# A change to a kernel

A Trainium2 kernel in raw Bass. Each change is traced through the code before it is run; then its result is given, and at the end why.

## The inputs

From the reference program:

~~~python
kernel_name = 'mk_adaln_d2_jaxref_r4_12a803'
~~~

The reference program's inputs, by name, type and shape:

~~~text
L0_attn_x: float32 [4, 1024, 256]
L0_attn_Wq: float32 [256, 256]
L0_attn_bq: float32 [256]
L0_attn_Wk: float32 [256, 256]
L0_attn_bk: float32 [256]
L0_attn_Wv: float32 [256, 256]
L0_attn_bv: float32 [256]
L0_attn_Wo: float32 [256, 256]
L0_attn_bo: float32 [256]
L0_ffn_Wg: float32 [256, 256]
L0_ffn_bg: float32 [256]
L0_ffn_We: float32 [8, 256, 256]
L0_ffn_be: float32 [8, 256]
L0_c: float32 [4, 256]
L0_wmod: float32 [256, 1536]
L1_attn_W_qkv: float32 [256, 3072]
L1_attn_b_qkv: float32 [3072]
L1_attn_W_out: float32 [1024, 256]
L1_attn_b_out: float32 [256]
L1_ffn_ln1_w: float32 [256]
L1_ffn_c_attn_w: float32 [256, 768]
L1_ffn_c_proj_w: float32 [256, 256]
L1_ffn_ln2_w: float32 [256]
L1_ffn_router_w: float32 [256, 8]
L1_ffn_w1: float32 [256, 4096]
L1_ffn_w2: float32 [4096, 256]
L1_c: float32 [4, 256]
L1_wmod: float32 [256, 1536]
~~~

## The kernel

This version passes the check below. Parts that the changes do not touch are left out, as marked.

~~~python
from contextlib import ExitStack
import concourse.bass as bass
from concourse import mybir
F32 = mybir.dt.float32
BF16 = mybir.dt.bfloat16
U32 = mybir.dt.uint32
ALU = mybir.AluOpType
ACT = mybir.ActivationFunctionType
AX = mybir.AxisListType.X
P = 128
B = 4
N = 1024
D = 256
NT = N // P
KC = D // P
EPS = 1e-5
TOPK = 32
E = 8
F = 512
FC = F // P
NEG_REPLACED = -3.0e38
class Attn:
    def __init__(self, name, slot, head, topk, bias, mask):
        self.name, self.slot, self.topk, self.bias = name, slot, topk, bias
        self.hg = P // slot
        self.groups = 16 // self.hg
        self.scale = float(head) ** -0.5
        self.mask = mask
        self.narrow = head == 16
        self.units = NT * self.hg
        self.pairs = self.units // 2
        self.order = (0, 2, 4, 6, 7, 5, 3, 1) if topk or slot == 64 else tuple(range(NT))
        self.chunks = [(i // 4 + 1) for i in self.order for _ in range(self.hg)]
        self.chunk_at = [sum(self.chunks[:u]) for u in range(self.units + 1)]
    def unit(self, u):
        return self.order[u // self.hg], u % self.hg
    def unit_of(self, i, j):
        return self.order.index(i) * self.hg + j
    def seconds(self, u):
        return sum(c == 2 for c in self.chunks[:u])
    def units_before(self, u, back, first):
        n = u - back + 1
        return max(n, 0) if first else n
    def chunks_before(self, u, back, first):
        n = self.units_before(u, back, first)
        return self.chunk_at[n] if n >= 0 else self.chunk_at[n + self.units] - self.chunk_at[-1]
    def each_group(self, eng, b, group, tail):
        with eng.Fori(0, 1) as g:
            group(g, b * self.groups + g, True)
        with eng.Fori(1, self.groups) as g:
            group(g, b * self.groups + g, False)
        tail(self.groups - 1, b * self.groups + (self.groups - 1))
A0 = Attn("a0", 32, 16, True, True, 0)
A1 = Attn("a1", 64, 64, False, True, 1)
A2 = Attn("a2", 32, 16, False, False, 0)
LNS = ["n0", "n1", "n2", "n3", "n4", "n5"]
class Chain:
    def __init__(self, eng, sem):
        self.eng, self.sem, self.n = eng, sem, 0
    def mark(self, ins):
        ins.then_inc(self.sem, 1)
        self.n += 1
        return self.n
    def need(self, n):
        self.eng.wait_ge(self.sem, n)
    def restart(self):
        self.eng.wait_ge(self.sem, self.n)
        self.eng.sem_clear(self.sem)
        self.n = 0
def build(nc, x, ct, wmod, wqkv, bqk, bv, wo, bo, ffn_wg, ffn_bg, ffn_we, ffn_be, ln_w, router_w, w1, w2, out):
    ctx = ExitStack()
    with ctx:
        def sb(name, shape, dt=F32):
            return ctx.enter_context(nc.sbuf_tensor(name, shape, dt))
        def ps(name, shape, dt=F32):
            return ctx.enter_context(nc.psum_tensor(name, shape, dt))
        def sem(name):
            return ctx.enter_context(nc.semaphore(name))
        mod_dram = nc.dram_tensor("mod_rows", (B, 2, 6, D), F32, kind="Internal").ap()
        pA = [ps(f"pA{i}", [P, N]) for i in range(2)]
        pT = [ps(f"pT{i}", [P, 512]) for i in range(2)]
        pO = ps("pO", [P, N])
        ident = sb("ident", [P, P])
        identm = sb("identm", [P, P], BF16)
        tri = sb("tri", [P, 2, P], BF16)
        iota8 = sb("iota8", [P, E])
        mhalf = sb("mhalf", [P, NT])
# ... lines 88 to 95 left out
        X = sb("X", [P, NT, D])
        Z = sb("Z", [P, NT, D])
# ... lines 98 to 107 left out
        bv_bc = sb("bv_bc", [P, P])
# ... lines 109 to 121 left out
        oall_w = stack[:, 1, :, :].rearrange("p h n -> p (h n)").bitcast(F32).rearrange("p (g n) -> p g n", g=8)
        ssb = sb("ssb", [P, 4, N])
        work = sb("work", [P, 2, N])
        pr = sb("pr", [P, 4, N])
        prT = sb("prT", [P, 4, N])
        keep = sb("keep", [P, 2, N], BF16)
# ... lines 128 to 131 left out
        vals = sb("vals", [P, 4, TOPK])
        nmax = sb("nmax", [P, 4])
        rsum = sb("rsum", [P, 32])
        rinv = sb("rinv", [P, 32])
# ... lines 136 to 151 left out
        H = [pr[:, 2 * i:2 * i + 2, :].rearrange("p a (f n) -> p (a f) n", n=512) for i in range(2)]
# ... lines 153 to 184 left out
        only = {"narrow": ("wn", "pn", "fn", "hn", "rn", "st", "vn", "vw", "vg"), "wide": ("w", "eqk", "ev"),
                "topk": ("cp", "th", "k", "p", "rs"), "plain": (), "bias": ("bs",)}
        at = {}
        for a in (A0, A1, A2):
            without = only["wide" if a.narrow else "narrow"] + (() if a.topk else only["topk"])\
                + (() if a.bias else only["bias"])
            at[a.name] = {k: sem(f"{a.name}_{k}") for k in (
# ... lines 192 to 223 left out
                "x",
            ) if k not in without}
        f0 = {k: sem(f"f0_{k}") for k in (
            "w",
# ... lines 228 to 250 left out
        N_WLD = 16 * 9
        TERMS = ((0, 0), (0, 1), (1, 0), (0, 2), (2, 0), (1, 1))
        KROWS = 16 * len(TERMS)
# ... lines 254 to 256 left out
        def _(sp):
# ... lines 258 to 277 left out
            def group_weights(a, g):
                s = at[a.name]
                sp.dma_start(wq, gw_d[a.name][bass.ds(g, 1)].rearrange("a p k n -> (a p) k n"))\
                  .then_inc(s["w"], 16)
                if a.bias:
                    sp.dma_start(bqk_sb[:, :], bqk[1][bass.ds(g, 1)].rearrange("a p n -> (a p) n"))\
                      .then_inc(s["w"], 16)
                    sp.dma_start(bv_bc[:, :], bv[1][bass.ds(g, 1)].partition_broadcast(P)
                                 .rearrange("p a n -> p (a n)")).then_inc(s["w"], 16)
            with sp.Fori(0, B) as b:
                sp.wait_ge(s_out, b * 16)
                sp.dma_start(X[:, :, :], x[bass.ds(b, 1)].rearrange("a (t p) d -> p (a t) d", p=P))\
                  .then_inc(s_bld, 16)
                sp.dma_start(fmr[0:24, :], mod_dram[bass.ds(b, 1)]
                             .rearrange("a l j (c p) -> (a l j c) p", p=P)).then_inc(s_bld, 16)
                for i, (l, j) in enumerate(((0, 2), (0, 5), (1, 2), (1, 3), (1, 4), (1, 5))):
                    sp.dma_start(bc[:, i, :], mod_dram[bass.ds(b, 1), l, j, :].partition_broadcast(P)
                                 .rearrange("p a n -> p (a n)")).then_inc(s_bld, 16)
                prev = None
                for n, a in enumerate((A0, A1, A2)):
                    if prev is not None:
                        sp.wait_ge(at[prev.name]["y"], b * NT + NT)
                    sp.dma_start(wo_sb[:, 0:a.groups, :], wo[n]).then_inc(at[a.name]["wo"], 16)
                    if a.narrow:
                        s = at[a.name]
                        sp.dma_start(wqn, wqkv[n]).then_inc(s["wn"], 16)
                        for c in range(KC):
                            for part_no in range(3):
                                if part_no < 2:
                                    sp.wait_ge(s["hn"], b * 8 + 4 * c + 2 * part_no + 2)
                                else:
                                    sp.wait_ge(s["rn"], b * 8 + 4 * c + 4)
                                for side in range(2):
                                    q = 2 * c + side
                                    src = lowp[:, q, :] if part_no == 2 else part[:, 2 * q + part_no, :]
                                    for t, term in enumerate(TERMS):
                                        if term[side] == part_no:
                                            sp.dma_start(stack[16 * t:16 * t + 16, side, 8 * c:8 * c + 8, :],
                                                         src).then_inc(s["st"], 16)
                    else:
                        group_weights(a, 0)
                        with sp.Fori(0, a.groups - 1) as g:
                            sp.wait_ge(at[a.name]["s"], (b * a.groups + g) * a.units + 1)
                            group_weights(a, g + 1)
                    if a is A0:
                        sp.wait_ge(at["a0"]["y"], b * NT + NT)
                        sp.dma_start(we, ffn_we).then_inc(f0["w"], 16)
                    prev = a
                sp.wait_ge(at["a2"]["y"], b * NT + NT)
                def expert(par, e):
                    sp.dma_start(w1_sb[par], w1[bass.ds(e, 1)].rearrange("a p k n -> (a p) k n"))\
                      .then_inc(m1["w%d" % par], 16)
                    sp.dma_start(w2_sb[par], w2[bass.ds(e, 1)].rearrange("a p k n -> (a p) k n"))\
                      .then_inc(m1["w%d" % par], 16)
                expert(0, 0)
                with sp.Fori(0, E // 2 - 1) as ep:
                    it = b * (E // 2) + ep
                    sp.wait_ge(m1["y"], it * 2 * NT)
                    expert(1, ep * 2 + 1)
                    sp.wait_ge(m1["y"], it * 2 * NT + NT)
                    expert(0, ep * 2 + 2)
                sp.wait_ge(m1["y"], (b * (E // 2) + E // 2 - 1) * 2 * NT)
                expert(1, E - 1)
                sp.wait_ge(s_fin, b + 1)
                sp.dma_start(out[bass.ds(b, 1)].rearrange("a (t p) d -> p (a t) d", p=P), X[:, :, :])\
                  .then_inc(s_out, 16)
            sp.wait_ge(s_out, B * 16)
        @block.gpsimd
        def _(pool):
            c = Chain(pool, s_const)
            c.mark(pool.memset(ident[:, :], 0.0))
            c.mark(pool.memset(identm[:, :], 0.0))
            c.mark(pool.memset(tri[:, :, :], 0.0))
            c.mark(pool.memset(mhalf[:, :], -0.5))
            c.mark(pool.memset(fmr[:, :], 0.0))
            c.mark(pool.memset(ones2[:, :], 1.0))
            c.mark(pool.iota(iota8[:, :], pattern=[[1, E]], base=0, channel_multiplier=0,
                             allow_small_or_imprecise_dtypes=True))
            c.need(c.n)
            c.mark(pool.affine_select(out=ident[:, :], in_=ident[:, :], compare_op=ALU.not_equal, fill=1.0,
                                      base=0, pattern=[[-1, P]], channel_multiplier=1))
            c.mark(pool.affine_select(out=identm[:, :], in_=identm[:, :], compare_op=ALU.not_equal, fill=80.0,
                                      base=0, pattern=[[-1, P]], channel_multiplier=1))
            for m, value in ((0, -(2.0 ** 90)), (1, -125.0)):
                c.mark(pool.affine_select(out=tri[:, m, :], in_=tri[:, m, :], compare_op=ALU.is_ge, fill=value,
                                          base=0, pattern=[[-1, P]], channel_multiplier=1))
            def norm(n, b):
                for h in range(2):
                    pool.wait_ge(ln[n]["var"], b * 2 + h + 1)
                    pool.tensor_tensor(rstd[:, 4 * h:4 * h + 4], ve[:, 4 * h:4 * h + 4], mhalf[:, 0:4], ALU.pow)\
                        .then_inc(ln[n]["rs"], 1)
            def narrow(a, b):
                s = at[a.name]
                U = a.units
                steps = 1 + (a.pairs if a.topk else 0)
                def group(g, it, first):
                    carried = [0]
                    def carrier():
                        pool.wait_ge(s["vw"], it * steps + carried[0])
                        pool.tensor_tensor(thr[:, :], ones2[:, :], ones2[:, :], ALU.mult).then_inc(s["vw"], 1)
                        carried[0] += 1
                    def values():
                        pool.wait_ge(s["vn"], b * 4 + 4)
                        pool.wait_ge(s["pv"], it * a.pairs)
                        carrier()
                        pool.tensor_copy(vs[:, :, :], vall[:, bass.ds(g, 1), :, :].rearrange("p a t d -> p (a t) d"))\
                            .then_inc(s["vg"], 1)
                    def select(p):
# ... lines 386 to 390 left out
                        for u in us:
                            pool.tensor_scalar(keep[:, u % 2, 0:w], ssb[:, u % 4, 0:w],
                                               vals[:, u % 4, TOPK - 1:TOPK], None, ALU.is_ge)\
                                .then_inc(s["k"], 1)
                        for u in us:
                            pool.wait_ge(s["k"], it * U + u + 1)
                            pool.wait_ge(s["e"], it * U + u + 1)
                            pool.tensor_tensor(pr[:, u % 4, 0:w], keep[:, u % 2, 0:w], pr[:, u % 4, 0:w],
                                               ALU.mult).then_inc(s["p"], 1)
                    if not a.topk:
                        values()
                        return
# ... lines 403 to 407 left out
            with pool.Fori(0, B) as b:
                norm("n0", b)
                narrow(A0, b)
                norm("n1", b)
                pool.memset(qm, 0.0).then_inc(s_qz, 1)
                for n in LNS[2:5]:
                    norm(n, b)
                narrow(A2, b)
                norm("n5", b)
        N_CONST = 11
        @block.scalar
        def _(act):
            chain = Chain(act, ac)
            act.wait_ge(s_mld, 48)
            act.activation(csig[:, :, :, :], ctile[:, :, :, :], ACT.Exp, scale=-1.0).then_inc(s_cexp, 1)
            act.wait_ge(s_wld, N_WLD)
            def norm(n, b, scale, shift):
                s = ln[n]
                for idx in range(4):
                    half, c = idx // 2, idx % 2
                    act.wait_ge(s["tr"], b * 4 + idx + 1)
                    act.activation(hT[:, c, half * 512:half * 512 + 512], pT[idx % 2][:, :], ACT.Identity,
                                   scale=scale[:, c:c + 1],
                                   bias=shift[:, c:c + 1] if shift is not None else 0.0).then_inc(s["ev"], 1)
            def project_narrow(a, b):
                s = at[a.name]
                if a.bias:
                    act.mul(bq_n[:, :], bqk_n[:, 0, :], a.scale).then_inc(s["bs"], 1)
                    act.wait_ge(s["bs"], b + 1)
                for c in range(KC):
                    for x in range(2):
                        q = 2 * c + x
                        act.wait_ge(s["pn"], b * 4 + q + 1)
                        bias = (bq_n if x == 0 else bqk_n[:, 1, :])[:, c:c + 1] if a.bias else 0.0
                        act.activation(full[:, q, :], pA[x][:, :], ACT.Identity, scale=a.scale if x == 0 else 1.0,
                                       bias=bias).then_inc(s["fn"], 1)
                    for x in range(2):
                        q = 2 * c + x
                        act.wait_ge(s["fn"], b * 4 + q + 1)
                        act.activation(part[:, 4 * c + 2 * x, :], full[:, q, :], ACT.Copy).then_inc(s["hn"], 1)
                    for x in range(2):
                        q = 2 * c + x
                        act.wait_ge(s["rn"], b * 8 + 4 * c + x + 1)
                        act.activation(part[:, 4 * c + 2 * x + 1, :], full[:, q, :], ACT.Copy).then_inc(s["hn"], 1)
            def attention(a, b):
                s = at[a.name]
                U, CH = a.units, a.chunk_at[-1]
                nw = 48 if a.bias else 16
                if a.narrow:
                    project_narrow(a, b)
                def row_sum(u, it, first):
                    w = (a.unit(u)[0] + 1) * P
                    act.wait_ge(s["p"], it * U + u + 1)
                    act.wait_ge(s["rs"], it * U + a.units_before(u, 2, first))
                    act.activation(junk[:, u % 2, 0:w], pr[:, u % 4, 0:w], ACT.Copy,
                                   accum_out=rsum[:, u:u + 1]).then_inc(s["rs"], 1)
                def out_of_psum(u, it, c0, first):
                    i, j = a.unit(u)
                    for c in range(c0, a.chunks[u]):
                        q = a.chunk_at[u] + c
                        w = min(i + 1 - 4 * c, 4) * P
                        act.wait_ge(s["t"], it * CH + q + 1)
                        act.wait_ge(s["pv"], it * a.pairs + (max(u // 2 - 1, 0) if first else u // 2 - 1))
                        act.activation(prT[:, u % 4, c * 512:c * 512 + w], pT[q % 2][:, 0:w], ACT.Copy)\
                           .then_inc(s["te"] if c == 0 else s["te2"], 1)
                def inverse(it):
                    act.wait_ge(s["bc"], it + 1)
                    act.wait_ge(s["o"], it)
                    for h in range(2):
                        act.activation(rbc[:, h * 512:h * 512 + 512], pT[h][:, :], ACT.Copy).then_inc(s["be"], 1)
                def group(g, it, first):
                    if not a.narrow:
                        act.wait_ge(s["w"], it * nw + nw)
                        act.mul(bq_s[:, :], bqk_sb[:, 0:1], a.scale).then_inc(s["bs"], 1)
                        act.wait_ge(s["bs"], it + 1)
                        act.wait_ge(s_qz, b + 1)
                        act.wait_ge(s["pj"], it * 3 + 1)
                        for j in range(a.hg):
                            sl = slice(j * a.slot, (j + 1) * a.slot)
                            act.activation(qm[sl, j, :], pA[0][sl, :], ACT.Identity, scale=a.scale,
                                           bias=bq_s[sl, :]).then_inc(s["eqk"], 1)
                        act.wait_ge(s["pj"], it * 3 + 2)
                        act.activation(kT, pA[1][:, :], ACT.Identity, bias=bqk_sb[:, 1:2])\
                           .then_inc(s["eqk"], 1)
                        if not first:
                            inverse(it - 1)
                    def copy(u):
                        w = (a.unit(u)[0] + 1) * P
                        act.wait_ge(s["s"], it * U + u + 1)
                        act.wait_ge(s["p"], it * U + a.units_before(u, 4, first))
                        act.activation(ssb[:, u % 4, 0:w], pA[u % 2][:, 0:w], ACT.Copy).then_inc(s["cp"], 1)
                    def exp_topk(u):
                        w = (a.unit(u)[0] + 1) * P
                        act.wait_ge(s["mx"], it * a.pairs + u // 2 + 1)
                        act.wait_ge(s["rs"], it * U + a.units_before(u, 4, first))
                        act.wait_ge(s["t"], it * CH + a.chunks_before(u, 4, first))
                        act.activation(pr[:, u % 4, 0:w], ssb[:, u % 4, 0:w], ACT.Exp,
                                       bias=nmax[:, u % 4:u % 4 + 1]).then_inc(s["e"], 1)
                    def exp_plain(u):
                        w = (a.unit(u)[0] + 1) * P
                        if u == 0:
                            act.wait_ge(s["ri"], it)
                        act.wait_ge(s["s"], it * U + u + 1)
                        act.wait_ge(s["mx"], it * U + u + 1)
                        act.wait_ge(s["t"], it * CH + a.chunks_before(u, 4, first))
                        act.activation(pr[:, u % 4, 0:w], pA[u % 2][:, 0:w], ACT.Exp,
                                       bias=nmax[:, u % 4:u % 4 + 1],
                                       accum_out=rsum[:, u:u + 1]).then_inc(s["e"], 1)
                    if a.topk:
                        copy(0)
                        copy(1)
                        for p in range(a.pairs):
                            for u in (2 * p, 2 * p + 1):
                                exp_topk(u)
                            for u in (2 * p + 2, 2 * p + 3):
                                if u < U:
                                    copy(u)
                            if p == 0 and not first:
                                end(it - 1)
                            if p == 1 and not first:
                                act.wait_ge(s["ri"], it)
                            if p >= 1:
                                for u in (2 * p - 2, 2 * p - 1):
                                    row_sum(u, it, first)
                                if p == 1 and not first:
                                    inverse(it - 1)
                                for u in (2 * p - 2, 2 * p - 1):
                                    out_of_psum(u, it, 0, first)
                    else:
                        for u in range(U):
                            exp_plain(u)
                            if a.narrow and u == 1 and not first:
                                inverse(it - 1)
                            if u >= 1:
                                out_of_psum(u - 1, it, 1, first)
                        out_of_psum(U - 1, it, 1, first)
                def end(it):
                    for u in (U - 2, U - 1):
                        row_sum(u, it, False)
                    for u in (U - 2, U - 1):
                        out_of_psum(u, it, 0, False)
                def tail(g, it):
                    if a.topk:
                        end(it)
                    inverse(it)
                a.each_group(act, b, group, tail)
            with act.Fori(0, B) as b:
                act.wait_ge(s_fmt, b + 1)
                act.activation(fm[:, :, :, :].rearrange("p l j c -> p (l j c)"), pT[0][:, 0:24], ACT.Copy)\
                   .then_inc(s_fm, 1)
                act.wait_ge(s_fm, b + 1)
# ... lines 559 to 562 left out
                for t in range(NT):
                    act.activation(lg[:, t, :], lg[:, t, :], ACT.Exp, bias=gsm[:, t, 0:1],
                                   accum_out=gsm[:, t, 1:2]).then_inc(f0["se"], 1)
                norm("n2", b, fm[:, 1, 1, :], fm[:, 1, 0, :])
# ... lines 567 to 570 left out
                act.wait_ge(m1["df"], b + 1)
                act.activation(gsm[:, :, 1], gsm[:, :, 0], ACT.Exp).then_inc(m1["e1"], 1)
                with act.Fori(0, E // 2) as ep:
                    it = b * (E // 2) + ep
                    for par in range(2):
                        for half in range(2):
                            for f in range(FC):
                                q = (par * 2 + half) * FC + f
                                act.wait_ge(m1["h"], it * 4 * FC + q + 1)
                                act.wait_ge(m1["y"], it * 2 * NT + max((par * 2 + half - 1) * 4, 0))
                                act.activation(H[half][:, f, :], pA[q // 2 % 2][:, q % 2 * 512:q % 2 * 512 + 512],
                                               ACT.Gelu).then_inc(m1["ge"], 1)
        @block.tensor
        def _(pe):
            pe.wait_ge(s_const, N_CONST)
            pe.wait_ge(s_csil, 1)
            for l in range(2):
                if l:
                    pe.wait_ge(s_mrow, 1)
                for c in range(3):
                    for k in range(KC):
                        mm = pe.matmul(pA[c // 2][0:B, c % 2 * 512:c % 2 * 512 + 512], csig[:, l, k, :],
                                       wm_sb[l][:, k, c * 512:c * 512 + 512], start=(k == 0), stop=(k == KC - 1))
                mm.then_inc(s_mmm, 1)
            pe.wait_ge(s_wld, N_WLD)
            def norm(n, b):
                s = ln[n]
                for idx in range(4):
                    half, c = idx // 2, idx % 2
                    if c == 0:
                        pe.wait_ge(s["xn"], b * NT + 4 * half + 4)
                    if idx >= 2:
                        pe.wait_ge(s["ev"], b * 4 + idx - 1)
                    for t in range(4):
                        mm = pe.transpose(pT[idx % 2][:, t * P:t * P + P],
                                          xn[:, 4 * half + t, c * P:c * P + P], ident[:, :])
                    mm.then_inc(s["tr"], 1)
            def project_narrow(a, b, n):
                s = at[a.name]
                pe.wait_ge(ln[n]["ev"], b * 4 + 4)
                pe.wait_ge(s["wn"], b * 16 + 16)
                for c in range(KC):
                    for x in range(2):
                        if c:
                            pe.wait_ge(s["fn"], b * 4 + x + 1)
                        for h in range(2):
                            for k in range(KC):
                                mm = pe.matmul(pA[x][:, h * 512:h * 512 + 512],
                                               wqn[:, k, x * D + c * P:x * D + c * P + P],
                                               hT[:, k, h * 512:h * 512 + 512],
# ... lines 621 to 623 left out
                for t in range(NT):
                    if t >= 4:
                        pe.wait_ge(s["vn"], b * 4 + t // 2 - 1)
                    for k in range(KC):
                        mm = pe.matmul(pA[t // 2 % 2][:, t % 2 * 512:t % 2 * 512 + 512], hT[:, k, t * P:t * P + P],
                                       wqn[:, k, 2 * D:2 * D + 4 * P], start=(k == 0), stop=(k == KC - 1))
                    mm.then_inc(s["pj"], 1)
            def attention(a, b, n):
                s = at[a.name]
                U, CH = a.units, a.chunk_at[-1]
                nw = 48 if a.bias else 16
                done = s["cp"] if a.topk else s["e"]
                U2 = a.seconds(U)
                def free(q, it):
                    if q < 0:
                        pe.wait_ge(s["te"], it * U)
                        pe.wait_ge(s["te2"], it * U2)
                        pe.wait_ge(s["o"], it)
                        return
                    u = next(u for u in range(U) if a.chunk_at[u + 1] > q)
                    if q == a.chunk_at[u]:
                        pe.wait_ge(s["te"], it * U + u + 1)
                    else:
                        pe.wait_ge(s["te2"], it * U2 + a.seconds(u + 1))
                def turn(u, it):
                    i, j = a.unit(u)
                    pe.wait_ge(s["p"] if a.topk else s["e"], it * U + u + 1)
                    for c in range(a.chunks[u]):
                        q = a.chunk_at[u] + c
                        free(q - 2, it)
                        for kb in range(4 * c, min(4 * c + 4, i + 1)):
                            mm = pe.transpose(pT[q % 2][:, kb % 4 * P:kb % 4 * P + P],
                                              pr[:, u % 4, kb * P:kb * P + P], ident[:, :])
                        mm.then_inc(s["t"], 1)
                def values(p, it, halves=(0, 1)):
# ... lines 659 to 663 left out
                    if p == 0:
                        pe.wait_ge(s["o"], it)
                        if a.narrow:
                            pe.wait_ge(s["vg"], it + 1)
                    for kb in range(0 if 0 in halves else mid, i + 1 if 1 in halves else mid):
# ... lines 669 to 676 left out
                def broadcast(it):
                    pe.wait_ge(s["te"], it * U + U)
                    pe.wait_ge(s["te2"], it * U2 + U2)
                    pe.wait_ge(s["ri"], it + 1)
                    for i in range(NT):
                        for j in range(a.hg):
                            sl = slice(j * a.slot, (j + 1) * a.slot)
                            u = a.unit_of(i, j)
                            mm = pe.matmul(pT[i // 4][sl, i % 4 * P:i % 4 * P + P],
                                           rinv[:, u:u + 1].to_broadcast([P, a.slot]), ident[:, :],
                                           start=True, stop=True)
                    mm.then_inc(s["bc"], 1)
                def tail_turns(it):
                    if a.topk:
                        turn(U - 2, it)
                        turn(U - 1, it)
                        values(a.pairs - 2, it)
                def tail_end(it):
                    values(a.pairs - 1, it)
                    broadcast(it)
                def group(g, it, first):
                    if first and a.narrow:
                        pe.wait_ge(s["vn"], b * 4 + 4)
                        pe.wait_ge(s["st"], (b + 1) * 16 * 2 * KC * len(TERMS))
                    elif first:
                        pe.wait_ge(ln[n]["ev"], b * 4 + 4)
                    if not a.narrow:
                        pe.wait_ge(done, it * U)
                        pe.wait_ge(s["w"], it * nw + nw)
                        for w in range(2):
                            for h in range(2):
                                for k in range(KC):
                                    mm = pe.matmul(pA[w][:, h * 512:h * 512 + 512], wq[:, k, w * P:w * P + P],
                                                   hT[:, k, h * 512:h * 512 + 512],
                                                   start=(k == 0), stop=(k == KC - 1))
                            mm.then_inc(s["pj"], 1)
                        if not first:
                            tail_turns(it - 1)
                            tail_end(it - 1)
                        pe.wait_ge(s["eqk"], it * (a.hg + 1) + a.hg)
                        for t in range(NT):
                            for k in range(KC):
                                mm = pe.matmul(pA[0][:, t * P:t * P + P], hT[:, k, t * P:t * P + P],
                                               wq[:, k, 2 * P:3 * P], start=(k == 0), stop=(k == KC - 1))
                        mm.then_inc(s["pj"], 1)
                        pe.wait_ge(s["eqk"], it * (a.hg + 1) + a.hg + 1)
                        pe.wait_ge(s["ev"], it + 1)
                    def scores(u):
                        i, j = a.unit(u)
                        pe.wait_ge(done, it * U + a.units_before(u, 2, first or not a.narrow))
                        w = (i + 1) * P
                        for lo in range(0, w, 512):
                            hi = min(lo + 512, w)
                            if a.narrow:
                                h = g * a.hg + j
                                q = stack[0:KROWS, 0, bass.ds(h, 1), i * P:i * P + P].rearrange("p a n -> p (a n)")
                                k = stack[0:KROWS, 1, bass.ds(h, 1), lo:hi].rearrange("p a n -> p (a n)")
                            else:
                                q, k = qm[:, j, i * P:i * P + P], kT[:, lo:hi]
                            mm = pe.matmul(pA[u % 2][:, lo:hi], q, k, start=True, stop=(hi < w))
                        mm = pe.matmul(pA[u % 2][:, w - P:w], identm[:, :], tri[:, a.mask, :],
                                       start=False, stop=True)
                        mm.then_inc(s["s"], 1)
                    for u in range(2):
                        scores(u)
                    if a.narrow and not a.topk and not first:
                        tail_turns(it - 1)
                        tail_end(it - 1)
                    for p in range(a.pairs):
                        for u in (2 * p, 2 * p + 1):
                            if u + 2 < U:
                                scores(u + 2)
                            if not a.topk:
                                turn(u, it)
                                if p:
                                    values(p - 1, it, (u % 2,))
                        if a.topk:
                            if p == 0 and not first:
                                tail_turns(it - 1)
                            if p == 1 and not first:
                                tail_end(it - 1)
                            if p >= 1:
                                turn(2 * p - 2, it)
                                turn(2 * p - 1, it)
                            if p >= 2:
                                values(p - 2, it)
                def tail(g, it):
                    tail_turns(it)
                    tail_end(it)
                if a.narrow:
                    project_narrow(a, b, n)
                a.each_group(pe, b, group, tail)
                pe.wait_ge(s["o"], b * a.groups + a.groups)
                pe.wait_ge(s["wo"], b * 16 + 16)
                pe.wait_ge(s["te"], (b * a.groups + a.groups) * U)
                pe.wait_ge(s["te2"], (b * a.groups + a.groups) * a.seconds(U))
                oall = oall_n if a.narrow else oall_w
                for t in range(NT):
                    if t >= 2:
                        pe.wait_ge(s["x"], b * NT + t - 1)
                    for g in range(a.groups):
                        mm = pe.matmul(pT[t % 2][:, 0:D], oall[:, g, t * P:t * P + P], wo_sb[:, g, :],
                                       start=(g == 0), stop=(g == a.groups - 1))
                    mm.then_inc(s["y"], 1)
            with pe.Fori(0, B) as b:
# ... lines 782 to 786 left out
                norm("n1", b)
                pe.wait_ge(ln["n1"]["ev"], b * 4 + 4)
                for t in range(NT):
                    if t >= 2:
# ... lines 791 to 796 left out
                def experts(t):
                    for half in range(2):
                        if t >= 1:
                            pe.wait_ge(f0["yc"], b * 2 * NT + 2 * t + half - 1)
                        for e2 in range(2):
                            e = 4 * half + 2 * e2
                            for k in range(KC):
                                mm = pe.matmul(pA[half][:, e2 * 512:e2 * 512 + 512], hT[:, k, t * P:t * P + P],
                                               we[:, k, e:e + 2, :], start=(k == 0), stop=(k == KC - 1))
                        mm.then_inc(f0["y"], 1)
# ... lines 807 to 812 left out
                for t in range(NT):
                    if t >= 2:
                        pe.wait_ge(f0["x"], b * NT + t - 1)
                    pe.matmul(pT[t % 2][:, 0:D], gT[:, t * P:t * P + P], be[:, :], start=True, stop=True)\
                      .then_inc(f0["yb"], 1)
                    if t:
# ... lines 819 to 823 left out
                norm("n5", b)
                pe.wait_ge(ln["n5"]["ev"], b * 4 + 4)
                for t in range(NT):
                    for k in range(KC):
# ... lines 828 to 830 left out
                with pe.Fori(0, E // 2) as ep:
                    it = b * (E // 2) + ep
                    def hidden(r):
# ... lines 834 to 836 left out
                        for f in range(FC):
                            q = r * FC + f
                            pe.wait_ge(m1["ge"], it * 4 * FC + max(q - 3, 0))
                            for k in range(KC):
                                mm = pe.matmul(pA[q // 2 % 2][:, q % 2 * 512:q % 2 * 512 + 512],
                                               w1_sb[par][:, k, f * P:f * P + P],
                                               hT[:, k, half * 512:half * 512 + 512],
                                               start=(k == 0), stop=(k == KC - 1))
                            mm.then_inc(m1["h"], 1)
                    def down(r):
                        par, half = r // 2, r % 2
                        if r == 0:
                            pe.wait_ge(m1["df"], b + 1)
                        pe.wait_ge(m1["ge"], it * 4 * FC + (r + 1) * FC)
                        for t in range(4):
                            q = r * 4 + t
                            pe.wait_ge(m1["z"], it * 2 * NT + max(q - 1, 0))
                            for f in range(FC):
                                mm = pe.matmul(pT[q % 2][:, 0:D], H[half][:, f, t * P:t * P + P],
                                               w2_sb[par][:, f, :], start=(f == 0), stop=(f == FC - 1))
                            mm.then_inc(m1["y"], 1)
# ... lines 858 to 863 left out
        def _(v):
# ... lines 865 to 896 left out
            def stats(t, src):
                ch.need(ch.mark(v.bn_stats(st[:, t, :], src[:, t, :])))
                ch.mark(v.bn_aggr(mv[:, t, :], st[:, t, :]))
            def variance(n, h):
                ch.need(ch.n)
                v.tensor_scalar(ve[:, 4 * h:4 * h + 4], mv[:, 4 * h:4 * h + 4, 1], EPS, None, ALU.add)\
                 .then_inc(ln[n]["var"], 1)
            def normal(n, b, src, h):
                v.wait_ge(ln[n]["rs"], b * 2 + h + 1)
                for t in range(4 * h, 4 * h + 4):
                    v.tensor_scalar(xn[:, t, :], src[:, t, :], mv[:, t, 0:1], rstd[:, t:t + 1],
                                    ALU.subtract, ALU.mult).then_inc(ln[n]["xn"], 1)
            def norm(n, b, src):
                for h in range(2):
                    at0 = ch.n
                    for t in range(4):
                        ch.mark(v.bn_stats(st[:, 4 * h + t, :], src[:, 4 * h + t, :]))
                    for t in range(4):
                        ch.need(at0 + t + 1)
                        ch.mark(v.bn_aggr(mv[:, 4 * h + t, :], st[:, 4 * h + t, :]))
                    variance(n, h)
                for h in range(2):
                    normal(n, b, src, h)
            def norm_on_the_way(n, t, added, b, src):
                if t:
                    v.wait_ge(added, b * NT + t)
                    stats(t - 1, src)
                    if t == 4:
                        variance(n, 0)
            def norm_end(n, added, b, src):
                normal(n, b, src, 0)
                v.wait_ge(added, b * NT + NT)
                stats(NT - 1, src)
                variance(n, 1)
                normal(n, b, src, 1)
            def attention(a, b):
                s = at[a.name]
                U, CH = a.units, a.chunk_at[-1]
                nw = 48 if a.bias else 16
                if a.narrow:
                    for c in range(KC):
                        for x in range(2):
# ... lines 939 to 947 left out
                    for t2 in range(4):
                        v.wait_ge(s["pj"], b * NT + 2 * t2 + 2)
                        psv = pA[t2 % 2][:, :].rearrange("p (t g d) -> p g t d", t=2, d=P)
                        if a.bias:
                            v.tensor_tensor(vall[:, :, 2 * t2:2 * t2 + 2, :], psv,
# ... lines 953 to 957 left out
                ch.restart()
                oall = oall_n if a.narrow else oall_w
                def inverse(it):
                    v.wait_ge(s["rs"] if a.topk else s["e"], it * U + U)
                    v.reciprocal(rinv[:, 0:U], rsum[:, 0:U]).then_inc(s["ri"], 1)
                def normalise(g, it):
                    v.wait_ge(s["pv"], it * a.pairs + a.pairs)
                    v.wait_ge(s["be"], it * 2 + 2)
                    v.tensor_tensor(oall[:, bass.ds(g, 1), :].rearrange("p a n -> p (a n)"), pO[:, :], rbc[:, :],
                                    ALU.mult).then_inc(s["o"], 1)
                def tail(g, it):
                    inverse(it)
                    normalise(g, it)
                def group(g, it, first):
                    def select(p):
# ... lines 973 to 976 left out
                        if p:
                            ch.need(ch.n)
                        v.wait_ge(s["k"], it * U + a.units_before(us[0], 3, first))
                        v.wait_ge(s["cp"], it * U + us[0] + 2)
                        ch.mark(v.memset(step[:, :], 0.0))
                        for u in us:
                            last[u] = ch.mark(v.max(vals[:, u % 4, 0:8], ssb[:, u % 4, 0:w]))
                        ch.need(last[us[1]])
                        v.wait_ge(s["e"], it * U + a.units_before(us[0], 3, first))
                        c = us[0] % 4
                        v.tensor_scalar(nmax[:, c:c + 2], vals[:, c:c + 2, 0], -1.0, None, ALU.mult)\
                         .then_inc(s["mx"], 1)
                        for r in range(TOPK // 8 - 1):
                            for u in us:
                                ch.need(last[u])
                                src = ssb[:, u % 4, 0:w] if r == 0 else work[:, u % 2, 0:w]
                                last[u] = ch.mark(v.match_replace(
                                    out=work[:, u % 2, 0:w], in_to_replace=vals[:, u % 4, 8 * r:8 * r + 8],
                                    in_values=src, imm_value=NEG_REPLACED))
                            for u in us:
                                ch.need(last[u])
                                m = v.max(vals[:, u % 4, 8 * r + 8:8 * r + 16], work[:, u % 2, 0:w])
                                if r < TOPK // 8 - 2:
                                    last[u] = ch.mark(m)
                                else:
                                    m.then_inc(s["th"], 1)
                    def rowmax(u):
                        w = (a.unit(u)[0] + 1) * P
                        v.wait_ge(s["s"], it * U + u + 1)
                        v.wait_ge(s["e"], it * U + a.units_before(u, 4, first))
                        v.tensor_reduce(nmax[:, u % 4:u % 4 + 1], pA[u % 2][:, 0:w], AX, ALU.max,
                                        negate=True).then_inc(s["mx"], 1)
                    def out_of_psum(u):
                        w = min(a.unit(u)[0] + 1, 4) * P
                        q = a.chunk_at[u]
                        v.wait_ge(s["t"], it * CH + q + 1)
                        v.wait_ge(s["pv"], it * a.pairs + (max(u // 2 - 1, 0) if first else u // 2 - 1))
                        v.tensor_copy(prT[:, u % 4, 0:w], pT[q % 2][:, 0:w]).then_inc(s["te"], 1)
                    if a.topk:
                        for p in range(a.pairs):
                            select(p)
                            if p == 1 and not first:
                                inverse(it - 1)
                            if p == 2 and not first:
                                normalise(g - 1, it - 1)
                        ch.restart()
                        return
                    if not a.narrow:
                        if not first:
                            tail(g - 1, it - 1)
                        v.wait_ge(s["w"], it * nw + nw)
                        v.wait_ge(s["pj"], it * 3 + 3)
                        psv = pA[0][:, :].rearrange("p (t n) -> p t n", n=P)
                        v.tensor_tensor(vs[:, :, :], psv, bv_bc[:, :].unsqueeze(1).to_broadcast([P, NT, P]),
                                        ALU.add).then_inc(s["ev"], 1)
                    rowmax(0)
                    if a.narrow and not first:
                        inverse(it - 1)
                    rowmax(1)
                    if a.narrow and not first:
                        normalise(g - 1, it - 1)
                    for u in range(U):
# ... lines 1039 to 1042 left out
            def project(a, b, dst, bias, gate_row, n_next):
                s = at[a.name]
                for t in range(NT):
                    norm_on_the_way(n_next, t, s["x"], b, dst)
                    v.wait_ge(s["y"], b * NT + t + 1)
                    y = pT[t % 2][:, 0:D]
                    if bias is not None:
                        n = ch.mark(v.tensor_tensor(tmp[t % 2], y, bias, ALU.add))
                        ch.need(n)
# ... lines 1052 to 1056 left out
            with v.Fori(0, B) as b:
# ... lines 1058 to 1067 left out
                for t in range(NT):
                    ch.mark(v.max(v8[:, t, :], lg[:, t, :]))
                for t in range(NT):
                    ch.need(second + t + 1)
# ... lines 1072 to 1089 left out
                for t in range(NT):
                    norm_on_the_way("n2", t, f0["x"], b, X)
                    made = [0, 0]
                    for e in range(E):
                        c = e % 2
                        src = pA[e // 4][:, e % 4 * D:e % 4 * D + D]
                        if e % 4 == 0:
                            v.wait_ge(f0["y"], b * 2 * NT + 2 * t + e // 4 + 1)
# ... lines 1098 to 1163 left out
                with v.Fori(0, E // 2) as ep:
                    it = b * (E // 2) + ep
                    for q in range(2 * NT):
                        par, t = q // NT, q % NT
                        v.wait_ge(m1["y"], it * 2 * NT + q + 1)
                        v.wait_ge(m1["z"], it * 2 * NT + max(q - NT + 1, 0))
                        v.scalar_tensor_tensor(out=Z[:, t, :], in0=pT[q % 2][:, 0:D],
                                               scalar=gate[:, t, bass.ds(ep * 2 + par, 1)], in1=Z[:, t, :],
# ... lines 1172 to 1181 left out
_INS = ["x", "ct", "wmod0", "wmod1", "wqkv0", "wqkv1", "wqkv2", "bqk0", "bqk1", "bv0", "bv1", "wo0", "wo1", "wo2",
        "bo0", "bo1", "ffn_wg", "ffn_bg", "ffn_we", "ffn_be", "ln_w", "router_w", "w1", "w2"]
def kernel(**inp):
# ... lines 1185 to 1187 left out
    def slots(w, slot):
        w = np.asarray(w)
        d = w.shape[-1] // 16
        w = w.reshape(w.shape[:-1] + (16, d))
        if d < slot:
            pad = np.zeros(w.shape[:-1] + (slot - d,), w.dtype)
            w = np.concatenate([w, pad], axis=-1)
        return w.reshape(w.shape[:-2] + (16 * slot // P, P))
    def group(wq, wk, wv, slot):
        ws = [slots(w, slot).reshape(KC, P, -1, P).transpose(2, 1, 0, 3) for w in (wq, wk, wv)]
        return np.ascontiguousarray(np.concatenate(ws, axis=3))
    def spread(w):
        w = np.asarray(w)
        return w.reshape(w.shape[:-1] + (KC, 8, 16)).swapaxes(-1, -2).reshape(w.shape)
    def narrow(wq, wk, wv):
        wq, wk = spread(wq), spread(wk)
        w = np.concatenate([wq, wk, slots(wv, 32).reshape(D, 4 * P)], axis=1)
        return np.ascontiguousarray(w.reshape(KC, P, N).transpose(1, 0, 2))
    def out_weights(w, slot):
        return np.ascontiguousarray(slots(np.asarray(w).T, slot).transpose(2, 1, 0))
# ... lines 1208 to 1236 left out
    for name in _INS:
        arrays[f"in_{name}"] = np.ascontiguousarray(arr[name])
        ap[name] = nc.dram_tensor(f"in_{name}", arr[name].shape, F32, kind="ExternalInput").ap()
    out = nc.dram_tensor("out_0", (B, N, D), F32, kind="ExternalOutput").ap()
# ... lines 1241 to 1247 left out
~~~

## The check

Each version is built for the chip and then run in the instruction-level simulator with its race detector on. The run must end, and the outputs must be finite and agree with the reference within bounds. A version can fail by a data race, a semaphore race, a deadlock, NaN or inf, wrong values, a read of memory that it has not written, or a refusal by the build. The simulator fills memory that was never written with NaN and refuses most reads of bytes that still belong to an earlier tile. The race detector takes semaphore waits and drains, with what follows from them, as order. Queue order serves between TensorE's matmuls and transposes, except in the row-tile case below; on another engine it does not order a compute instruction's write after an earlier compute instruction's read, whatever the distance. It also counts as data races, when nothing orders them, two engines on one PSUM bank and 32-partition quadrant, reads included; two matmuls from different row tiles of one tiling mode into one bank and quadrant; and two Pool instructions in which different Q7 cores both read or both write the same 16 partitions, the cores being counted from each operand's start partition. A wait on an engine's compute instruction covers its earlier compute instructions. Most reads of SBUF or PSUM bytes last written under another tensor's name are refused, padding included.

## Change 1, to the kernel above

~~~diff
--- before.py
+++ after.py
@@ -29,6 +29,7 @@
         self.narrow = head == 16
         self.units = NT * self.hg
         self.pairs = self.units // 2
+        self.even = 0 if self.narrow else 1
         self.order = (0, 2, 4, 6, 7, 5, 3, 1) if topk or slot == 64 else tuple(range(NT))
         self.chunks = [(i // 4 + 1) for i in self.order for _ in range(self.hg)]
         self.chunk_at = [sum(self.chunks[:u]) for u in range(self.units + 1)]
@@ -495,7 +496,7 @@
                         w = (a.unit(u)[0] + 1) * P
                         act.wait_ge(s["s"], it * U + u + 1)
                         act.wait_ge(s["p"], it * U + a.units_before(u, 4, first))
-                        act.activation(ssb[:, u % 4, 0:w], pA[u % 2][:, 0:w], ACT.Copy).then_inc(s["cp"], 1)
+                        act.activation(ssb[:, u % 4, 0:w], pA[(u + a.even) % 2][:, 0:w], ACT.Copy).then_inc(s["cp"], 1)
                     def exp_topk(u):
                         w = (a.unit(u)[0] + 1) * P
                         act.wait_ge(s["mx"], it * a.pairs + u // 2 + 1)
@@ -510,7 +511,7 @@
                         act.wait_ge(s["s"], it * U + u + 1)
                         act.wait_ge(s["mx"], it * U + u + 1)
                         act.wait_ge(s["t"], it * CH + a.chunks_before(u, 4, first))
-                        act.activation(pr[:, u % 4, 0:w], pA[u % 2][:, 0:w], ACT.Exp,
+                        act.activation(pr[:, u % 4, 0:w], pA[(u + a.even) % 2][:, 0:w], ACT.Exp,
                                        bias=nmax[:, u % 4:u % 4 + 1],
                                        accum_out=rsum[:, u:u + 1]).then_inc(s["e"], 1)
                     if a.topk:
@@ -720,7 +721,6 @@
                                                wq[:, k, 2 * P:3 * P], start=(k == 0), stop=(k == KC - 1))
                         mm.then_inc(s["pj"], 1)
                         pe.wait_ge(s["eqk"], it * (a.hg + 1) + a.hg + 1)
-                        pe.wait_ge(s["ev"], it + 1)
                     def scores(u):
                         i, j = a.unit(u)
                         pe.wait_ge(done, it * U + a.units_before(u, 2, first or not a.narrow))
@@ -733,11 +733,13 @@
                                 k = stack[0:KROWS, 1, bass.ds(h, 1), lo:hi].rearrange("p a n -> p (a n)")
                             else:
                                 q, k = qm[:, j, i * P:i * P + P], kT[:, lo:hi]
-                            mm = pe.matmul(pA[u % 2][:, lo:hi], q, k, start=True, stop=(hi < w))
-                        mm = pe.matmul(pA[u % 2][:, w - P:w], identm[:, :], tri[:, a.mask, :],
+                            mm = pe.matmul(pA[(u + a.even) % 2][:, lo:hi], q, k, start=True, stop=(hi < w))
+                        mm = pe.matmul(pA[(u + a.even) % 2][:, w - P:w], identm[:, :], tri[:, a.mask, :],
                                        start=False, stop=True)
                         mm.then_inc(s["s"], 1)
                     for u in range(2):
+                        if u and not a.narrow:
+                            pe.wait_ge(s["ev"], it + 1)
                         scores(u)
                     if a.narrow and not a.topk and not first:
                         tail_turns(it - 1)
@@ -1004,7 +1006,7 @@
                         w = (a.unit(u)[0] + 1) * P
                         v.wait_ge(s["s"], it * U + u + 1)
                         v.wait_ge(s["e"], it * U + a.units_before(u, 4, first))
-                        v.tensor_reduce(nmax[:, u % 4:u % 4 + 1], pA[u % 2][:, 0:w], AX, ALU.max,
+                        v.tensor_reduce(nmax[:, u % 4:u % 4 + 1], pA[(u + a.even) % 2][:, 0:w], AX, ALU.max,
                                         negate=True).then_inc(s["mx"], 1)
                     def out_of_psum(u):
                         w = min(a.unit(u)[0] + 1, 4) * P
~~~

### Trace

1. The diff, in order.
 - `Attn`: new `self.even`, 0 for narrow A0 and A2, 1 for wide A1.
 - ACT `copy(u)`: reads `pA[(u + a.even) % 2]`; writes `ssb`, increments `s["cp"]`.
 - ACT `exp_plain(u)`: the same index change; writes `pr` and `rsum`, increments `s["e"]`.
 - PE `group`: the wait `pe.wait_ge(s["ev"], it + 1)` before the scores is removed.
 - PE `scores(u)`: the two writes go to `pA[(u + a.even) % 2]`; increments `s["s"]`.
 - PE start loop: `s["ev"]` is waited for only before `scores(1)` on the wide path.
 - DVE `rowmax(u)`: reads `pA[(u + a.even) % 2]`, writes `nmax`, increments `s["mx"]`.

2. `even` is set after `self.narrow`, so the name exists. A0 and A2 have head 16 and give 0, so every index is unchanged there. The removed wait stood under `if not a.narrow:`, and the new one has `not a.narrow`. The narrow paths are unchanged. `copy` runs only under `a.topk`, which is A0, so that hunk has no effect.

3. A1 values: slot 64, hg = 2, groups = 8, U = 16, pairs = 8, nw = 48. Unit 0 is now in `pA[1]`, unit 1 in `pA[0]`, unit 2 in `pA[1]`, unit 15 in `pA[0]`. Writer `scores`, reader `rowmax` and reader `exp_plain` all use the same expression, so each reads the unit it means. `turn` reads `pr` and both `out_of_psum` helpers read `pT`, with untouched indices. Lines 1039 to 1042 of the DVE loop are left out and are not guessed at.

4. Does `scores(0)` into `pA[1]` hit a live reader? At it = 0 the K projection is in `pA[1]`, read by `act.activation(kT, pA[1][:, :], ...)`, the third `eqk` increment of the group. PE waits `s["eqk"] >= it * 3 + 3`, so 3 at it = 0, and 15 at it = 4. That closes the ACT read. The DVE read of V is of `pA[0]`, two other banks: each `pA` is 1024 fp32, or 4 KiB, two 2 KiB banks. The Trainium skill's PSUM page makes the conflict one of bank and quadrant, so DVE on `pA[0]` and PE on `pA[1]` do not collide.

5. Does `scores(1)` into `pA[0]` meet the DVE add of V? `pe.wait_ge(s["ev"], it + 1)` stands before it at u = 1, and the add carries that increment. This closes. Later units: u = 2 waits `e >= it*16 + 1`, so unit 0 has left `pA[1]`; u = 7 waits for 6, so unit 5 has left `pA[0]`; u = 15 waits for 14, so unit 13 has left `pA[0]`. Each exp waits for its `mx`, so the DVE `rowmax` read is covered as well.

6. Accumulation flags: unit 0 has i = 0, w = 128, one `start=True` matmul at 0:128 of `pA[1]`, then the mask matmul at the same columns with `start=False`. For the last unit of index 7 (w = 1024), the two starts fall in separate banks and the mask adds to 896:1024. The bits are those that this unit's own start set. No fault.

7. Group boundary: the next Q/K projections write both `pA` tensors after `pe.wait_ge(done, it * U)`, at it = 1 `e >= 16`. All exps are done, whichever parity. The V projection into `pA[0]` waits for `eqk` at it*3 + 2, both `qm` reads. After A1, the turns have waited on every `e`, so A2's projections find both tensors free. This is independent of the swap.

8. Can the move deadlock? DVE: `tail(g-1)`, then `w`, `pj >= it*3 + 3`, the add with `ev`, then `rowmax(0)` waiting `s >= it*16 + 1`. PE: third `pj`, `scores(0)`, wait `ev`, `scores(1)`. The add needs only `pj`, already given, so no cycle arises. `vs` is read by `values`, which comes after the `ev` wait in PE order. Some lines in `values` are left out, but its calls all follow `scores(1)`.

9. What else rested on the removed wait? It stood before the first `s["s"]` increment of each A1 group. Who waits on that increment? Besides ACT and DVE, SP: `sp.wait_ge(at[a.name]["s"], (b * a.groups + g) * a.units + 1)` and then `group_weights(a, g + 1)`. At b = 0, g = 0 the value is 1, which is exactly `scores(0)` of group 0. The DMAs then overwrite `wq`, `bqk_sb` and `bv_bc`.

10. Each buffer is tested against s >= 1.
 - `wq`: PE's three projections read it and precede `scores(0)`; the Trainium skill's TensorE page says matmuls complete in program order. Closed.
 - `bqk_sb`: read by `act.mul(bq_s...)` and by the `kT` activation as bias. `scores(0)` follows `eqk >= 3`, which the `kT` activation gives and which comes after the `bs` wait. Closed.
 - `bv_bc`: read by DVE in `v.tensor_tensor(vs[:, :, :], psv, bv_bc[:, :]...)`, whose only increment is `ev`. In the old code PE saw `ev >= 1` before `scores(0)`, so `s >= 1` implied that the read was finished. In the new code PE passes `scores(0)` with only `eqk` in hand.

11. Does another line order that read before the DMA? For g = 0, SP waits only for `s >= 1`. `s` reaches 1 from `scores(0)`, after `pj` = 3 is issued and `eqk` = 3. DVE needs `w` and `pj` only, and no one on the chain to SP waits on DVE's add. `done` at it = 0 is 0 for u = 0. `s["w"]` orders the old load before the read, not the read before the new load. The DVE `rowmax(0)` that follows the add feeds `mx`, not `s`. So the add's read of `bv_bc` [P, 128] fp32 and the DMA write of `bv_bc` for group 1 are unordered.

12. Middle trip, b = 0, g = 3: SP waits `s >= 49`, given by `scores(0)` of it = 3. The `ev` seen so far by PE is 3, covering groups 0 to 2 only; the add of group 3 is uncovered. Last trip g = 6: `s >= 97`, `ev` seen is 6, the add of it = 6 uncovered. Group 7 has no load after it within the batch; the next batch's load follows A2's... more exactly, it comes after `s_out` and later `y` waits, so it is ordered.

13. Could this be a semaphore race instead? DVE's `w >= it*48 + 48` may see group g+1's increments early. Those are issued only after PE met that same `w` value in full, so the threshold was reached before by the right three DMAs. The wait admits no ambiguous set.

14. Ranking: the missing order on `bv_bc` exists in every schedule, first at b = 0, g = 0 of A1. Wrong values would arise only if the DMA landed before the add, which its latency makes unlikely; the race detector, working from order, does not need that. The PSUM swap itself is sound. The forecast is a data race between SP's load of `bv_bc` and DVE's read of it.

Verdict before the run: it fails with a data race (chance of passing: 4 in 100).

### Result

The version failed with a data race.

~~~text
RaceCondition: Single-core race (core 0)
WRITE(bv_bc) without proper synchronization with prior op READ(bv_bc) which is DVE instruction #1303, but this WRITE is only synchronized with DVE instructions through #1302. The current op is SDMA packets on HWDGE queue of SP (qSPDynamicHW) engines 0,1,2,3,4,5,6,7,8,9,10,11,12,13,14,15 (#55 on engine 0).
Prior Instruction I-10364 : DVE TensorTensor wait:S[a1_pj]>=R[DVE_tmp_10361] out=[dt.float32@vs_set:[[1024, 128], [1, 1024]]] in=[dt.float32@pA0_set:[[1024, 128], [1, 1024]], dt.float32@bv_bc_set:[[128, 128], [0, 8], [1, 128]]] op=AluOpType.add  update:S[a1_ev]++1
Current Instruction I-194 :  SP DMACopy out=[dt.float32@bv_bc_set:[[128, 128], [1, 128]], R64[SP_bcreg0_lo:SP_bcreg0_hi]] in=[dt.float32@in_bv1_set:R[SP_tmp_192][[0, 128], [1, 128]], R64[SP_bcreg0_lo:SP_bcreg0_hi]] queue=qSPDynamicHW mode=Copy oob_is_err=True cce_op=AluOpType.bypass single_packet=False ant_dge_precooked=True  update:S[a1_w]+=16
~~~

## Trying a fix

Steps 9 to 11 found it: I-194, SP's load of `bv_bc`, follows only `s >= 1` from `scores(0)`, so I-10364, DVE #1303, is uncovered. SP needs that add's `a1_ev` count before reloading; waiting there leaves the early `scores(0)` intact.

~~~diff
--- before.py
+++ after.py
@@ -320,4 +320,5 @@
                         with sp.Fori(0, a.groups - 1) as g:
                             sp.wait_ge(at[a.name]["s"], (b * a.groups + g) * a.units + 1)
+                            sp.wait_ge(at[a.name]["ev"], b * a.groups + g + 1)
                             group_weights(a, g + 1)
                     if a is A0:
~~~

Each A1 group increments `ev` once, so SP waits for 1 at b = 0, g = 0 and 7 at g = 6, each time the add of the group being replaced. The next increment needs the new `w` count, hence follows this wait. The add needs nothing from the new load, so no deadlock. The `s` wait still guards `wq` and `bqk_sb`. A fault in left-out lines remains the small risk. Chance of passing: 95 in 100.

The patched version passed the check.

The pass bears out that the missing link was the add's `ev` count; the patched version was not run on a chip. The patch cures the fault and keeps the change whole. The new wait stands before all of `group_weights`, so the `wq` and `bqk_sb` loads wait for the add too, though only `bv_bc` needs it.

## Why change 1 failed

The Trainium skill's architecture page gives the deciding rule: engines run in parallel and are ordered only through semaphores. Before the change, PE's `ev` wait stood ahead of `scores(0)`, so the first `s` increment of a group carried the add's completion to SP. On a chip, a load that landed early would give the add the next group's bias; how often was not measured.

The trace in hindsight. The real cause was reached in steps 9 to 11. Recounted, the deciding step 12 holds: thresholds 49 at g = 3 and 97 at g = 6, with `ev` seen as 3 and 6.

Step 14's "its latency makes unlikely" is a guess; the result settles only that the order is missing. Step 3 left the DVE loop's missing lines open, and step 8 reasoned about `values` with some of its lines left out; the patched version's pass supports the `pA` swap under the checker. Step 8's "its calls all follow `scores(1)`" holds only for calls and scores of the same group: from the second group on, `tail_end(it - 1)` calls `values` for the previous group before the new group's `scores(0)`. PE had already waited for that earlier group's add, so the step's conclusion stands. Step 13's clearing of a semaphore race fits the result, a data race. The trace named no second fault, and none showed.

To carry over. When a semaphore wait is moved past an instruction that increments another semaphore, list every waiter on that increment, DMA reloads on other queues included, and check which buffer reads and writes the old wait had proved finished for them.
